# A change to a kernel

A Trainium2 kernel in Tile for eight cores. Each change is traced through the code before it is run; then its result is given, and at the end why.

## The inputs

From the reference program:

~~~python
kernel_name = 'mk_xattn_ffn_d1_seqx_r8_8928dd'
~~~

The reference program's inputs, by name, type and shape, before any split over the cores:

~~~text
x: bfloat16 [32, 128, 128]
ctx_2048: bfloat16 [32, 128, 256]
mask_BxS2_fk1: bfloat16 [32, 128]
L0_xattn_W_src: bfloat16 [256, 256]
L0_xattn_b_src: bfloat16 [256]
L0_xattn_W_tgt: bfloat16 [128, 128]
L0_xattn_b_tgt: bfloat16 [128]
L0_xattn_W_out: bfloat16 [128, 256]
L0_xattn_b_out: bfloat16 [128]
L0_ffn_gate_w: bfloat16 [8, 128]
L0_ffn_gate_b: bfloat16 [8]
L0_ffn_w0: bfloat16 [8, 256, 128]
L0_ffn_b0: bfloat16 [8, 256]
L0_ffn_w1: bfloat16 [8, 256, 128]
L0_ffn_b1: bfloat16 [8, 256]
L0_ffn_w2: bfloat16 [8, 128, 256]
L0_ffn_b2: bfloat16 [8, 128]
~~~

## The kernel

This version passes the check below.

~~~python
import contextlib
import concourse.bass as bass
import concourse.tile as tile
from concourse import mybir
from concourse.libnrt import (
    PhysicalAddress,
    get_dma_mask_from_physical,
    logical_to_physical_core_id,
)
from concourse.masks import make_identity
BF16 = mybir.dt.bfloat16
F16 = mybir.dt.float16
F32 = mybir.dt.float32
ACT = mybir.ActivationFunctionType
ALU = mybir.AluOpType
AX = mybir.AxisListType
CORES = ("core_a", "core_b", "hbm")
SHIFT = 3.5
LO, HI = 0.03125, 32768.0
NE = 8
WARM = 4
def input_shard_spec():
    return {
        "x": (CORES, None, None),
        "ctx_2048": (CORES, None, None),
        "mask_BxS2_fk1": (CORES, None),
        "L0_ffn_w0": (CORES, None, None),
        "L0_ffn_w1": (CORES, None, None),
        "L0_ffn_w2": (CORES, None, None),
        "L0_ffn_b0": (CORES, None),
        "L0_ffn_b1": (CORES, None),
    }
def kernel(tc, ins, outs):
    nc = tc.nc
    pe, dve, act, pool, sp = nc.tensor, nc.vector, nc.scalar, nc.gpsimd, nc.sync
    out = outs[0]
    x, ctxd, mask = ins["x"], ins["ctx_2048"], ins["mask_BxS2_fk1"]
    st = contextlib.ExitStack()
    with st:
        cst = st.enter_context(tc.sbuf_pool(name="cst", bufs=1))
        sb = st.enter_context(tc.sbuf_pool(name="sb", bufs=1))
        ps = st.enter_context(tc.psum_pool(name="ps", bufs=3))
        pss = st.enter_context(tc.psum_pool(name="pss", bufs=1))
        def psum(shape, dt=F32, name="pt"):
            return ps.tile(shape, dt, name=name, tag="pt")
        def bank(tag, shape, dt=F32):
            return pss.tile(shape, dt, name=tag, tag=tag)
        misc = bank("misc", [128, 512])
        wall = sb.tile([128, 8, 6, 128], F16, name="wall")
        bads = sb.tile([128, 8, 1], F32, name="bads")
        again = sb.tile([128, 8, 2, 256], BF16, name="again")
        every = sb.tile([128, 8, 2, 256], BF16, name="every")
        cc = st.enter_context(tc.collective(replica_groups=[list(range(8))], shared_outs=[wall[:], every[:], bads[:], again[:]], sems=7))
        blk = contextlib.ExitStack()
        blk.enter_context(tc.block(schedule_with_timeline_sim=True))
        marks = {}
        def mark(name, inst):
            marks[name] = inst
        def in_order(*names):
            for first, then in zip(names, names[1:]):
                tc.add_manual_dep(marks[then].ins, marks[first].ins.name, mybir.DependencyInfo(mybir.DependencyClass.NoSync, mybir.DependencyReason.DATA), reason="order")
        def stoke(n, tag, after):
            for _ in range(n):
                f = bank(tag, [128, 512])
                mm = pe.matmul(f[:], lhsT=ones2[:, 0:128], rhs=ones2[:], start=True, stop=True)
                tc.add_manual_dep(mm.ins, after.ins.name, mybir.DependencyInfo(mybir.DependencyClass.Sync, mybir.DependencyReason.DATA), reason="warm")
        xs = sb.tile([128, 2, 2, 128], BF16, name="xs")
        ctx = sb.tile([128, 4, 256], BF16, name="ctx")
        wtgt = sb.tile([128, 128], BF16, name="wtgt")
        wsrc = sb.tile([128, 2, 256], BF16, name="wsrc")
        mskr = sb.tile([128, 512], BF16, name="mskr")
        mrow = sb.tile([1, 512], BF16, name="mrow")
        maskp = sb.tile([128, 2, 2], BF16, name="maskp")
        maskf = sb.tile([128, 2, 2], F32, name="maskf")
        bqc = sb.tile([128, 1], BF16, name="bqc")
        w1n = sb.tile([128, 2, 128], BF16, name="w1n")
        w0n = sb.tile([128, 2, 128], BF16, name="w0n")
        w2n = sb.tile([128, 256], BF16, name="w2n")
        b1c = sb.tile([128, 2], BF16, name="b1c")
        b0c = sb.tile([128, 2], BF16, name="b0c")
        wout = sb.tile([128, 256], BF16, name="wout")
        bvc = sb.tile([128, 1], BF16, name="bvc")
        boutr = sb.tile([128, 128], BF16, name="boutr")
        gbb = sb.tile([128, 8], BF16, name="gbb")
        gws = sb.tile([8, 128], BF16, name="gws")
        b2s = sb.tile([8, 128], BF16, name="b2s")
        idf = cst.tile([128, 128], F32, name="idf")
        ones = cst.tile([128, 128], BF16, name="ones")
        ones2 = cst.tile([128, 512], BF16, name="ones2")
        shf = cst.tile([128, 1], F32, name="shf")
        eps = cst.tile([128, 1], F32, name="eps")
        mhalf = cst.tile([128, 4], F32, name="mhalf")
        sel = cst.tile([128, 2, 4, 32], BF16, name="sel")
        selk = cst.tile([128, 2, 4, 32], BF16, name="selk")
        hin = cst.tile([128, 8], F32, name="hin")
        e16 = cst.tile([1, 4, 32], BF16, name="e16")
        c16 = cst.tile([128, 1], F32, name="c16")
        lrow = cst.tile([128, 4, 32], BF16, name="lrow")
        x2f = sb.tile([128, 2, 256], F16, name="x2f")
        scr = sb.tile([128, 2], F32, name="scr")
        sp.dma_start(out=xs[:].rearrange("p a j d -> p a (j d)"),
                     in_=x[:, :, :].rearrange("b t d -> (b t) d").rearrange("(a p j) d -> p a (j d)", a=2, j=2))
        wsrcv = ins["L0_xattn_W_src"][:, :].rearrange("(c o) i -> o c i", c=2)
        mflat = mask[:, :].rearrange("b t -> (b t)")
        sp.dma_start(out=wsrc[:], in_=wsrcv)
        sp.dma_start(out=wtgt[:], in_=ins["L0_xattn_W_tgt"][:, :])
        sp.dma_start(out=ctx[:, 0:2], in_=ctxd[0:2, :, :].rearrange("b s i -> s b i"))
        with nc.allow_non_contiguous_dma(reason="small vectors"):
            mark("bqc", pool.dma_start(out=bqc[:], in_=ins["L0_xattn_b_tgt"][:].rearrange("(o c) -> o c", c=1)))
            sp.dma_start(out=maskp[:], in_=mflat.rearrange("(a p j) -> p a j", a=2, j=2))
            sp.dma_start(out=mrow[:], in_=mflat.rearrange("(o n) -> o n", o=1))
        sp.dma_start(out=ctx[:, 2:4], in_=ctxd[2:4, :, :].rearrange("b s i -> s b i"))
        sp.dma_start(out=wout[:], in_=ins["L0_xattn_W_out"][:, :])
        pool.memset(idf[:], 0.0)
        mark("idf", pool.affine_select(out=idf[:], in_=idf[:], compare_op=ALU.not_equal, fill=1.0, base=0, pattern=[[-1, 128]], channel_multiplier=1))
        dve.memset(ones2[:], 1.0)
        dve.memset(ones[:], 1.0)
        dve.memset(shf[:], -SHIFT)
        dve.memset(eps[:], 1e-5)
        dve.memset(mhalf[:], -0.5)
        dve.memset(sel[:], 0.0)
        dve.memset(e16[:], 0.0)
        dve.memset(e16[:, :, 16:17], 1.0)
        dve.memset(lrow[:], 1.0 / 128)
        dve.memset(lrow[:, :, 16:17], 0.0)
        dve.memset(boutr[:], 0.0)
        gwc = sb.tile([128, 128], F32, name="gwc")
        mark("gwc", pool.memset(gwc[:], 0.0))
        for i in range(WARM):
            pe.matmul(misc[:], lhsT=ones2[:, 0:128], rhs=ones2[:], start=True, stop=True)
        sp.dma_start(out=mskr[:], in_=mflat.rearrange("(o n) -> o n", o=1).to_broadcast([128, 512]))
        with nc.allow_non_contiguous_dma(reason="small vectors"):
            sp.dma_start(out=w1n[:], in_=ins["L0_ffn_w1"][0, :, :].rearrange("(p c) d -> p c d", c=2))
            sp.dma_start(out=w0n[:], in_=ins["L0_ffn_w0"][0, :, :].rearrange("(p c) d -> p c d", c=2))
            sp.dma_start(out=w2n[:], in_=ins["L0_ffn_w2"][0, :, :])
            mark("b1c", pool.dma_start(out=b1c[:], in_=ins["L0_ffn_b1"][0, :].rearrange("(p c) -> p c", c=2)))
            mark("b0c", pool.dma_start(out=b0c[:], in_=ins["L0_ffn_b0"][0, :].rearrange("(p c) -> p c", c=2)))
            mark("bvc", pool.dma_start(out=bvc[:], in_=ins["L0_xattn_b_src"][128:256].rearrange("(o c) -> o c", c=1)))
            sp.dma_start(out=boutr[0:1, :], in_=ins["L0_xattn_b_out"][:].rearrange("(o c) -> o c", o=1))
            sp.dma_start(out=gws[:], in_=ins["L0_ffn_gate_w"][:, :])
            sp.dma_start(out=gbb[:], in_=ins["L0_ffn_gate_b"][:].rearrange("(o c) -> o c", o=1).to_broadcast([128, 8]))
            sp.dma_start(out=b2s[:], in_=ins["L0_ffn_b2"][:, :])
        act.activation(scr[:, 0:1], shf[:], ACT.Exp)
        idv = idf[:].rearrange("p (g h i) -> p g h i", g=2, h=4)
        dve.reduce_sum(hin[:], idf[:].rearrange("p (h i) -> p h i", h=8), axis=AX.X)
        dve.reduce_sum(c16[:], idf[:].rearrange("p (h i) -> p i h", h=4)[:, 16, :], axis=AX.X)
        mark("sel", dve.tensor_copy(sel[:, :, :, 0:16], idv))
        mark("sel2", dve.tensor_copy(selk[:], sel[:]))
        mark("selk", dve.tensor_tensor(out=selk[:, :, :, 16], in0=hin[:].rearrange("p (g h) -> p g h", g=2), in1=bqc[:].rearrange("p (g h) -> p g h", h=1).to_broadcast([128, 2, 4]), op=ALU.mult))
        mark("maskf", act.copy(maskf[:], maskp[:]))
        idb = cst.tile([128, 128], BF16, name="idb")
        dve.tensor_copy(idb[:], idf[:])
        idh = cst.tile([128, 128], F16, name="idh")
        mark("idh", dve.tensor_copy(idh[:], idf[:]))
        idh2 = cst.tile([128, 128], F16, name="idh2")
        mark("idh2", dve.tensor_scalar(out=idh2[:], in0=idf[:], scalar1=0.5, scalar2=None, op0=ALU.mult))
        idh128 = cst.tile([128, 128], F16, name="idh128")
        mark("idh128", dve.tensor_scalar(out=idh128[:], in0=idf[:], scalar1=128.0, scalar2=None, op0=ALU.mult))
        def selw(t, g):
            return t[:, g].rearrange("p h i -> p (h i)")
        junk = sb.tile([128, 128], F32, name="junk")
        def center(dst, src, pref, n=128):
            nm = sb.tile([128, 1], F32, name=pref + "nm")
            mark(pref + "0", act.activation(junk[0:n], src, ACT.Copy, scale=-1.0 / 128, accum_out=nm[0:n]))
            mark(pref, act.activation(dst, src, ACT.Identity, bias=nm[0:n, 0:1]))
        mvs, rs = {}, {}
        def stats1(src, pref, j):
            if j == 0:
                mvs[pref] = sb.tile([128, 2, 2], F32, name=pref + "mv")
                rs[pref] = sb.tile([128, 2, 6], F32, name=pref + "bs")
            bn = dve.bn_stats(rs[pref][:, j, :], src[:, j, :])
            mark(f"{pref}bs{j}", bn)
        def stats2(pref, root=False):
            bs, mv = rs[pref], mvs[pref]
            for j in range(2):
                mark(f"{pref}ag{j}", dve.bn_aggr(mv[:, j, :], bs[:, j, :]))
            ve = sb.tile([128, 2], F32, name=pref + "ve")
            if root:
                act.activation(ve[:], mv[:, :, 1], ACT.Sqrt, bias=eps[:, 0:1])
                r = rs[pref] = sb.tile([128, 2], F32, name=pref + "r")
                dve.reciprocal(r[:], ve[:])
                return
            mark(pref + "ve", dve.tensor_scalar(out=ve[:], in0=mv[:, :, 1], scalar1=1e-5, scalar2=None, op0=ALU.add))
            r = rs[pref] = sb.tile([128, 2], F32, name=pref + "r")
            mark(pref + "r", pool.tensor_tensor(out=r[:], in0=ve[:], in1=mhalf[:, 0:2], op=ALU.pow))
        def stats(src, pref, root=False):
            for j in range(2):
                stats1(src, pref, j)
            stats2(pref, root)
        def normalize(eng, src, dst, pref):
            for j in range(2):
                nm = eng.tensor_scalar(out=dst[:, j, :], in0=src[:, j, :], scalar1=mvs[pref][:, j, 0:1], scalar2=rs[pref][:, j:j + 1], op0=ALU.subtract, op1=ALU.mult)
                if j == 0:
                    mark(pref + "n0", nm)
            mark(pref + "n", nm)
        xT = sb.tile([128, 2, 2, 128], BF16, name="xT")
        xp = sb.tile([128, 2, 2, 128], F32, name="xp")
        dg = sb.tile([128, 2, 2, 128], F16, name="dg")
        rmk = sb.tile([128, 2, 256], F32, name="rmk")
        wtc = sb.tile([128, 128], F16, name="wtc")
        qT = sb.tile([128, 2, 2, 2, 128], F16, name="qT")
        kT = sb.tile([128, 2, 2, 2, 128], F16, name="kT")
        ctxT = sb.tile([128, 2, 2, 256], BF16, name="ctxT")
        wqT = sb.tile([128, 2, 128], F16, name="wqT")
        wkT = sb.tile([128, 2, 2, 128], F16, name="wkT")
        et = sb.tile([128, 2, 4, 2, 2, 128], F16, name="et")
        pscs, pvs, prs = {}, {}, {}
        def ctx_half(a, eng):
            pct = psum([128, 2, 2, 128], BF16) if a else bank("psc1", [128, 2, 2, 128], BF16)
            for ic in range(2):
                for b in range(2):
                    mm = pe.transpose(pct[:, ic, b, :], ctx[:, 2 * a + b, ic * 128:(ic + 1) * 128], idb[:])
                    if ic + b == 0:
                        mark(f"ct{a}s", mm)
            mark(f"ct{a}", mm)
            mark(f"ctx{a}", eng(ctxT[:, a], pct[:].rearrange("p c b s -> p c (b s)")))
        def turn_x():
            pxt = psum([128, 2, 2, 128], BF16)
            for a in range(2):
                for j in range(2):
                    pe.transpose(pxt[:, a, j, :], xs[:, a, j, :], idb[:])
            mark("xT", dve.tensor_copy(xT[:], pxt[:]))
        e16r = e16[:].rearrange("o h i -> o (h i)")
        def row_scale(a):
            prb = misc[:, 256 * a:256 * a + 256].rearrange("c (j p) -> c j p", j=2)
            pe.matmul(prb, lhsT=e16r, rhs=mrow[:].rearrange("o (a p j) -> o a j p", a=2, j=2)[:, a], start=True, stop=False, skip_group_check=True)
            for j in range(2):
                mark(f"dg{a}{j}", (pool if j else dve).tensor_scalar(out=dg[:, a, j, :], in0=idh128[:], scalar1=rs[f"l1{a}"][:, j:j + 1], scalar2=maskf[:, a, j:j + 1], op0=ALU.mult, op1=ALU.mult))
                pe.matmul(prb[:, j, :], lhsT=lrow[:].rearrange("p h i -> p (h i)"), rhs=dg[:, a, j, :], start=False, stop=True, skip_group_check=True)
            mark(f"rm{a}", (act.copy if a else dve.tensor_copy)(rmk[:, a].rearrange("c (j p) -> c j p", j=2), prb))
        pqs = {}
        def q_half(a, scale=True):
            pq = pqs[a] = bank(f"psc{a}", [128, 2, 2, 128])
            for g in range(2):
                mm = pe.matmul(pq[:, g], lhsT=wqT[:, g, :], rhs=xT[:, a], start=True, stop=True)
                if g == 0:
                    mark(f"qmm{a}", mm)
            if scale:
                q_scale(a)
        def q_scale(a):
            pq = pqs[a]
            mark(f"q{a}", dve.scalar_tensor_tensor(out=qT[:, a], in0=pq[:], scalar=c16[:, 0:1], in1=rmk[:, a].rearrange("c (o j p) -> c o j p", o=1, j=2).to_broadcast([128, 2, 2, 128]), op0=ALU.add, op1=ALU.mult))
        def k_half(a, eng):
            pk = bank("psc0" if a else "psc3", [128, 2, 256])
            for g in range(2):
                for ic in range(2):
                    mm = pe.matmul(pk[:, g, :], lhsT=wkT[:, ic, g, :], rhs=ctxT[:, a, ic, :], start=ic == 0, stop=ic == 1)
                    if g + ic == 0:
                        mark(f"km{a}", mm)
            mark(f"k{a}", eng(kT[:, a].rearrange("p g b s -> p g (b s)"), pk[:]))
        def score_half(a):
            psc = pscs[a] = [bank(f"psc{h}", [128, 2, 2, 128]) for h in range(4)]
            for b, g, h in ([(b, g, h) for h in range(4) for b in range(2) for g in range(2)] if a else [(b, g, h) for b in range(2) for g in range(2) for h in range(4)]):
                mm = marks[f"s{a}"] = (pe.matmul(psc[h][:, b, g, :].rearrange("p (j t) -> p j t", j=2),
                                        lhsT=kT[32 * h:32 * h + 32, a, g, b, :],
                                        rhs=qT[32 * h:32 * h + 32, a, g, :, 64 * b:64 * b + 64],
                                        start=True, stop=True, skip_group_check=True))
                if b + g + h == 0:
                    mark(f"sm{a}", mm)
        def exp_half(a):
            for h in range(4):
                mm = act.activation(et[:, a, h].rearrange("p b g t -> p (b g t)"), pscs[a][h][:].rearrange("p b g t -> p (b g t)"), ACT.Exp, bias=shf[:, 0:1], scale=0.25)
                if h == 0:
                    mark(f"ex{a}", mm)
                mark(f"ex{a}e", mm)
        w1p = sb.tile([128, 2, 128], F16, name="w1p")
        w0p = sb.tile([128, 2, 128], F16, name="w0p")
        mine = sb.tile([128, 6, 128], F16, name="mine")
        def expert_fold(wp, wn, bc, pref):
            for c in range(2):
                mark(f"{pref}{c}", pool.tensor_tensor(out=wp[:, c, :], in0=wn[:, c, :], in1=wn[:, c, 127:128].to_broadcast([128, 128]), op=ALU.subtract))
            pool.tensor_copy(wp[:, :, 127], bc[:])
        def turn_w2():
            pw2 = psum([128, 2, 128], BF16)
            for c in range(2):
                mm = pe.transpose(pw2[:, c, :], w2n[:].rearrange("p (h c) -> p c h", c=2)[:, c, :], idb[:])
            mark("w2m", mm)
            mark("w2e", act.copy(mine[:, 4:6], pw2[:]))
        def turn_w01():
            pw = psum([128, 4, 128], F16)
            for c in range(2):
                pe.transpose(pw[:, c, :], w1p[:, c, :], idh[:])
            for c in range(2):
                pe.transpose(pw[:, 2 + c, :], w0p[:, c, :], idh[:])
            mark("w01e", act.copy(mine[:, 0:4], pw[:]))
        wvT = sb.tile([128, 2, 128], BF16, name="wvT")
        ind = sb.tile([128, 4], F32, name="ind")
        va = sb.tile([128, 4, 8, 17], F16, name="va")
        bvb = sb.tile([128, 128], BF16, name="bvb")
        woT = sb.tile([128, 128], BF16, name="woT")
        wocf = sb.tile([128, 128], F32, name="wocf")
        woh = sb.tile([128, 128], F16, name="woh")
        wol = sb.tile([128, 128], BF16, name="wol")
        gwT = sb.tile([128, 8], F32, name="gwT")
        woF = sb.tile([128, 128], F32, name="woF")
        def keep_mask():
            pind = psum([128, 4])
            for b in range(4):
                pe.matmul(pind[:, b:b + 1], lhsT=mskr[:, b * 128:(b + 1) * 128], rhs=idb[:, 0:1], start=True, stop=True, skip_group_check=True)
            mark("ind", dve.tensor_scalar(out=ind[:], in0=pind[:], scalar1=0.0, scalar2=None, op0=ALU.not_equal))
            pool.tensor_copy(va[:, :, :, 16], ind[:].rearrange("p (b h) -> p b h", h=1).to_broadcast([128, 4, 8]))
        def value_weights():
            pwt = psum([128, 2, 128], BF16)
            for ic in range(2):
                mm = pe.transpose(pwt[:, ic, :], wsrc[:, 1, ic * 128:(ic + 1) * 128], idb[:])
                if ic == 0:
                    mark("vw", mm)
            mark("wv", dve.tensor_copy(wvT[:], pwt[:]))
        def values_mm(a):
            pv = pvs[a] = misc[:, 256:512].rearrange("p (b d) -> p b d", b=2)
            for b in range(2):
                for ic in range(2):
                    mm = pe.matmul(pv[:, b, :], lhsT=ctxT[:, a, ic, 128 * b:128 * b + 128], rhs=wvT[:, ic, :], start=ic == 0, stop=ic == 1)
                    if b + ic == 0:
                        mark(f"pv{a}", mm)
        def values(a):
            mark(f"va{a}", dve.tensor_tensor(out=va[:, 2 * a:2 * a + 2, :, 0:16], in0=pvs[a].rearrange("p b (h i) -> p b h i", h=8),
                                             in1=ind[:, 2 * a:2 * a + 2].rearrange("p (b h i) -> p b h i", h=1, i=1).to_broadcast([128, 2, 8, 16]), op=ALU.mult))
        def out_weights():
            pwt2 = psum([128, 128], BF16)
            pe.transpose(pwt2[:], wout[:, 128:256], idb[:])
            mark("woT", dve.tensor_copy(woT[:], pwt2[:]))
            act.copy(woF[:], pwt2[:])
        def row_weights():
            pwc = psum([128, 128])
            mark("wocm", pe.transpose(pwc[:], wocf[:], idf[:]))
            mark("woh", dve.tensor_copy(woh[:], pwc[:]))
            mark("wol", dve.tensor_tensor(out=wol[:], in0=pwc[:], in1=woh[:], op=ALU.subtract))
        def rows_mm(a):
            pr = prs[a] = (bank("psc1", [128, 256]) if a else psum([128, 256]))[:].rearrange("p (j d) -> p j d", j=2)
            for j in range(2):
                mark(f"pr{a}{j}", pe.matmul(pr[:, j, :], lhsT=xT[:, a, j, :], rhs=woh[:], start=True, stop=False))
                pe.matmul(pr[:, j, :], lhsT=xT[:, a, j, :], rhs=wol[:], start=False, stop=True)
        def rows_half(a):
            for j in range(2):
                marks[f"xp{a}{j}"] = marks[f"xp{a}"] = (dve.scalar_tensor_tensor(out=xp[:, a, j, :], in0=prs[a][:, j, :], scalar=rs[f"l1{a}"][:, j:j + 1], in1=xs[:, a, j, :], op0=ALU.mult, op1=ALU.add))
        def gate_weights():
            center(gwc[0:8, :], gws[:], "gsum", 8)
            pgw = psum([128, 128])
            mark("pgw", pe.transpose(pgw[:], gwc[:], idf[:]))
            mark("gwT", dve.tensor_copy(gwT[:], pgw[:, 0:8]))
        rd = sb.tile([128, 2, 2, 8], F32, name="rd")
        u = sb.tile([128, 2, 2, 128], F32, name="u")
        uT = sb.tile([128, 2, 2, 128], F32, name="uT")
        x1 = sb.tile([128, 2, 2, 128], F32, name="x1")
        n2 = sb.tile([128, 2, 2, 128], F16, name="n2")
        x2T = sb.tile([128, 2, 2, 128], F32, name="x2T")
        gT = sb.tile([8, 2, 2, 128], F16, name="gT")
        gb = sb.tile([128, 2, 8, 256], F16, name="gb")
        xg = sb.tile([128, 2, 8, 256], F16, name="xg")
        lgs, tops, s12s, ges, ths, ggs = {}, {}, {}, {}, {}, {}
        dm = sb.tile([128, 2, 2, 8], F32, name="dm")
        okc = sb.tile([128, 32], BF16, name="okc")
        cnt = sb.tile([128, 1], F32, name="cnt")
        bad = sb.tile([128, 1], F32, name="bad")
        anybad = sb.tile([128, 1], mybir.dt.int32, name="anybad")
        def safe_check():
            mark("okc", dve.tensor_scalar(out=okc[:], in0=dm[:].rearrange("p a b h -> p (a b h)"), scalar1=HI, scalar2=None, op0=ALU.is_le))
            pf = psum([128, 32])
            pe.matmul(pf[:], lhsT=ones[:], rhs=okc[:], start=True, stop=True)
            dve.reduce_sum(cnt[:], pf[:], axis=AX.X)
            dve.tensor_scalar(out=bad[:], in0=cnt[:], scalar1=4096.0, scalar2=None, op0=ALU.not_equal)
        neg = sb.tile([128, 512], F32, name="neg")
        sm = sb.tile([128, 4, 128], F32, name="sm")
        qs = sb.tile([128, 128], F16, name="qs")
        rmx = sb.tile([128, 4], F32, name="rmx")
        ets = sb.tile([128, 4, 128], F16, name="ets")
        def true_max_half(a):
            for b in range(2):
                for g in range(2):
                    ngb = neg[:, 128 * (2 * a + b):128 * (2 * a + b) + 128].rearrange("p (h s) -> p h s", h=1)
                    dve.tensor_copy(qs[:].rearrange("c (j t) -> c j t", j=2), qT[:, a, g, :, 64 * b:64 * b + 64])
                    for h in range(4):
                        pr = bank(f"psc{h}", [128, 128])
                        pe.matmul(pr[:].rearrange("p (h s) -> p h s", h=1), lhsT=qs[32 * h:32 * h + 32, :], rhs=kT[32 * h:32 * h + 32, a, g, b, :], start=True, stop=True)
                        dve.tensor_tensor(out=sm[:, h:h + 1, :], in0=pr[:].rearrange("p (h s) -> p h s", h=1), in1=ngb, op=ALU.add)
                    dve.reduce_max(rmx[:], sm[:], axis=AX.X)
                    dve.tensor_scalar(out=rmx[:], in0=rmx[:], scalar1=-0.25, scalar2=None, op0=ALU.mult)
                    for h in range(4):
                        act.activation(ets[:, h, :], sm[:, h, :], ACT.Exp, bias=rmx[:, h:h + 1], scale=0.25)
                    prt = psum([128, 4, 128], F16)
                    for h in range(4):
                        pe.transpose(prt[:, h, :], ets[:, h, :], idh[:])
                    dve.tensor_copy(et[:, a, :, b, g, :], prt[:])
        def av_half(a, flag=True):
            pu = misc[:, 0:272].rearrange("p (b h i) -> p b h i", b=2, h=8)
            for b in range(2):
                for g in range(2):
                    for h in range(4):
                        mm = pe.matmul(pu[:, b, g * 4 + h, :], lhsT=et[:, a, h, b, g, :], rhs=va[:, 2 * a + b, g * 4 + h, :], start=True, stop=True, skip_group_check=True)
                        if b + g + h == 0:
                            mark(f"av{a}", mm)
            mark(f"av{a}e", mm)
            mark(f"rd{a}", dve.reciprocal(rd[:, a], pu[:, :, :, 16]))
            mark(f"u{a}", dve.tensor_tensor(out=u[:, a].rearrange("p b (h i) -> p (b h) i", h=8),
                              in0=pu[:, :, :, 0:16].rearrange("p b h i -> p (b h) i"),
                              in1=rd[:, a].rearrange("p b (h i) -> p (b h) i", i=1).to_broadcast([128, 16, 16]), op=ALU.mult))
            if flag:
                mark(f"dm{a}", dve.scalar_tensor_tensor(out=dm[:, a], in0=rd[:, a], scalar=LO * HI, in1=pu[:, :, :, 16], op0=ALU.mult, op1=ALU.max))
        pos = {}
        def po_half(a):
            po = pos[a] = psum([128, 2, 128])
            for j in range(2):
                pe.matmul(po[:, j, :], lhsT=bvb[:], rhs=woT[:], start=j == 0, stop=False, skip_group_check=True)
                mm = pe.matmul(po[:, j, :], lhsT=ones[:], rhs=boutr[:], start=False, stop=False, skip_group_check=True)
            mark(f"pb{a}", mm)
        def add_rows(a):
            mark(f"x1{a}", dve.tensor_tensor(out=x1[:, a], in0=pos[a][:], in1=xp[:, a], op=ALU.add))
        def ut_half(a, eng):
            put = psum([128, 2, 128])
            for b in range(2):
                mm = pe.transpose(put[:, b, :], u[:, a, b, :], idf[:])
                if b == 0:
                    mark(f"uTT{a}", mm)
            mark(f"uTT{a}e", mm)
            mark(f"uT{a}", eng(uT[:, a].rearrange("c j (b p) -> c b j p", b=2), put[:].rearrange("c b (j p) -> c b j p", j=2)))
        def proj_half(a, eng):
            po_half(a)
            ut_half(a, eng)
        def proj2_half(a):
            po = pos[a]
            for j in range(2):
                mm = pe.matmul(po[:, j, :], lhsT=uT[:, a, j, :], rhs=woF[:], start=False, stop=True, skip_group_check=True)
                if j == 0:
                    mark(f"pu{a}", mm)
                mark(f"pu{a}e", mm)
        def raw_half(a, eng):
            pct = psum([128, 2, 128])
            for j in range(2):
                mark(f"xrT{a}", pe.transpose(pct[:, j, :], x1[:, a, j, :], idf[:]))
            mark(f"x2T{a}", eng(x2T[:, a], pct[:]))
        def trans_half(a):
            pnt = psum([128, 2, 128], F16)
            for j in range(2):
                mark(f"tr{a}", pe.transpose(pnt[:, j, :], n2[:, a, j, :], idh[:]))
            mark(f"x2f{a}", dve.tensor_copy(x2f[0:127, a].rearrange("c (j p) -> c j p", j=2), pnt[0:127]))
        def gate_logits(a):
            pl = psum([128, 2, 8])
            for j in range(2):
                mm = pe.matmul(pl[:, j, :], lhsT=x2T[:, a, j, :], rhs=gwT[:], start=True, stop=True)
            mark(f"lgm{a}", mm)
            lg = lgs[a] = sb.tile([128, 2, 8], F32, name=f"lg{a}")
            for j in range(2):
                mark(f"lg{a}", dve.scalar_tensor_tensor(out=lg[:, j, :], in0=pl[:, j, :], scalar=rs[f"l2{a}"][:, j:j + 1], in1=gbb[:], op0=ALU.mult, op1=ALU.add))
        def gate_top(a):
            lg = lgs[a]
            top = tops[a] = sb.tile([128, 2, 8], F32, name=f"top{a}")
            for j in range(2):
                mark(f"top{a}", dve.max(top[:, j, :], lg[:, j, :]))
        def gate_sum(a):
            lg, top = lgs[a], tops[a]
            s12 = s12s[a] = sb.tile([128, 2, 1], F32, name=f"s12{a}")
            dve.tensor_tensor(out=s12[:], in0=top[:, :, 0:1], in1=top[:, :, 1:2], op=ALU.add)
            ge = ges[a] = sb.tile([128, 2, 8], F32, name=f"ge{a}")
            dve.tensor_tensor(out=ge[:], in0=lg[:], in1=top[:, :, 1:2].to_broadcast([128, 2, 8]), op=ALU.is_ge)
        def gate_tanh(a):
            lg = lgs[a]
            ce = sb.tile([128, 2, 8], F32, name=f"ce{a}")
            mark(f"ce{a}", dve.scalar_tensor_tensor(out=ce[:], in0=s12s[a][:].to_broadcast([128, 2, 8]), scalar=-0.5, in1=lg[:], op0=ALU.mult, op1=ALU.add))
            th = ths[a] = sb.tile([128, 2, 8], F32, name=f"th{a}")
            mark(f"th{a}", act.activation(th[:], ce[:], ACT.Tanh))
        def gate2_half(a):
            gg = ggs[a] = sb.tile([128, 2, 8], F16, name=f"gg{a}")
            mark(f"gg{a}", dve.scalar_tensor_tensor(out=gg[:], in0=ths[a][:], scalar=1.0, in1=ges[a][:], op0=ALU.add, op1=ALU.mult))
        def weigh(a, ep, eng):
            mark(f"w{a}{ep}", eng.tensor_tensor(
                out=xg[:, a, 2 * ep:2 * ep + 2], in0=gb[:, a, 2 * ep:2 * ep + 2],
                in1=x2f[:, a].rearrange("c (e n) -> c e n", e=1).to_broadcast([128, 2, 256]), op=ALU.mult))
        def spread(a, ep, eng, tag="pt", evac=None, direct=False):
            gg = ggs[a]
            pg = psum([128, 2, 2, 128]) if tag == "pt" else bank(tag, [128, 2, 2, 128])
            for i in range(2):
                for j in range(2):
                    mark(f"sp{a}{ep}", pe.matmul(pg[:, i, j, :], lhsT=gg[:, j, 2 * ep + i:2 * ep + i + 1].to_broadcast([128, 128]), rhs=idh2[:], start=True, stop=True))
            if direct:
                mark(f"w{a}{ep}", dve.tensor_tensor(out=xg[:, a, 2 * ep:2 * ep + 2], in0=pg[:].rearrange("p e j n -> p e (j n)"), in1=x2f[:, a].rearrange("c (e n) -> c e n", e=1).to_broadcast([128, 2, 256]), op=ALU.mult))
                return
            mark(f"gb{a}{ep}", (evac or act.copy)(gb[:, a, 2 * ep:2 * ep + 2].rearrange("p e (j n) -> p e j n", j=2), pg[:]))
            weigh(a, ep, eng)
        rows = [nc.dram_tensor(f"gate_rows{a}", [8, 256], F16) for a in range(2)]
        def deal(a, e0):
            sp.dma_start(out=rows[a][:, :], in_=gT[:, a].rearrange("e j n -> e (j n)"))
            sp.dma_start(out=gb[:, a, e0:8], in_=rows[a][e0:8, :].rearrange("(o e) n -> o e n", o=1).to_broadcast([128, 8 - e0, 256]))
        def gtrans(a):
            pgt = psum([8, 2, 128], F16)
            for j in range(2):
                pe.transpose(pgt[:, j, :], ggs[a][:, j, :], idh[:])
            mark(f"gT{a}", dve.tensor_scalar(out=gT[:, a], in0=pgt[:], scalar1=0.5, scalar2=None, op0=ALU.mult))
        y = sb.tile([128, 2, 2, 128], BF16, name="y")
        sl = sb.tile([128, 2, 8, 512], F16, name="sl")
        ag = sb.tile([128, 2, 8, 2, 256], F16, name="ag")
        paccs = {}
        def up(a, e, tag=None):
            p1 = psum([128, 512]) if tag == "pt" else bank(tag or f"psc{e % 2}", [128, 512])
            for c in range(2):
                mm = pe.matmul(p1[:, c * 256:(c + 1) * 256], lhsT=wall[:, e, c, :], rhs=x2f[:, a], start=True, stop=True)
            marks[f"up{a}{e}"] = mm
            mark(f"sl{a}{e}", act.activation(sl[:, a, e, :], p1[:], ACT.Silu))
        p0s = sb.tile([128, 8, 512], F16, name="p0s")
        def gated(a, e, tag=None, split=False, muler=dve):
            p0 = psum([128, 512]) if tag == "pt" else bank(tag or f"psc{2 + e % 2}", [128, 512])
            for c in range(2):
                mark(f"gm{a}{e}", pe.matmul(p0[:, c * 256:(c + 1) * 256], lhsT=wall[:, e, 2 + c, :], rhs=xg[:, a, e, :], start=True, stop=True))
            if split:
                mark(f"ps{a}{e}", act.copy(p0s[:, e, :], p0[:]))
            mark(f"ag{a}{e}", muler.tensor_tensor(out=ag[:, a, e].rearrange("p c n -> p (c n)"), in0=p0s[:, e, :] if split else p0[:], in1=sl[:, a, e, :], op=ALU.mult))
        def down(a, e, clear=False):
            if e == 7:
                for j in range(2):
                    pe.matmul(paccs[a][:, j, :], lhsT=gT[:, a, j, :], rhs=b2s[:], start=False, stop=False, skip_group_check=True)
            if e == 0:
                paccs[a] = misc[:, 256 * a:256 * a + 256].rearrange("p (j n) -> p j n", j=2)
            for c in range(2):
                for j in range(2):
                    mark(f"dn{a}{e}", pe.matmul(paccs[a][:, j, :], lhsT=ag[:, a, e, c, j * 128:(j + 1) * 128], rhs=wall[:, e, 4 + c, :], start=clear and c == 0 and j == 0, stop=e == 7 and c == 1, skip_group_check=True))
        def finish_half(a):
            dve.tensor_tensor(out=y[:, a], in0=paccs[a], in1=x1[:, a], op=ALU.add)
        stats(xs[:, 0], "l10")
        turn_x()
        center(wtc[:], wtgt[:], "wtc")
        pwk = bank("psc0", [128, 2, 2, 128])
        for ic in range(2):
            for g in range(2):
                mark("wkm", pe.matmul(pwk[:, ic, g, :], lhsT=wsrc[:, 0, ic * 128:(ic + 1) * 128], rhs=selw(selk, g), start=True, stop=True))
        mark("wk", act.copy(wkT[:], pwk[:]))
        ctx_half(0, dve.tensor_copy)
        pwq = bank("psc2", [128, 2, 128])
        for g in range(2):
            pe.matmul(pwq[:, g, :], lhsT=wtc[:], rhs=selw(sel, g), start=True, stop=True)
        act.copy(wqT[:], pwq[:])
        row_scale(0)
        q_half(0)
        k_half(0, act.copy)
        stats(xs[:, 1], "l11")
        ctx_half(1, dve.tensor_copy)
        row_scale(1)
        center(wocf[:], wout[:, 0:128], "woc")
        value_weights()
        keep_mask()
        score_half(0)
        exp_half(0)
        out_weights()
        row_weights()
        values_mm(0)
        values(0)
        expert_fold(w1p, w1n, b1c, "f1")
        expert_fold(w0p, w0n, b0c, "f0")
        turn_w01()
        turn_w2()
        k_half(1, dve.tensor_copy)
        q_half(1)
        mark("bvb", pool.tensor_copy(bvb[:], bvc[:, 0:1].to_broadcast([128, 128])))
        mark("x2m", pool.memset(x2f[:], 1.0))
        in_order("idf", "bqc", "b1c")
        in_order("bqc", "b0c")
        in_order("bqc", "bvc")
        in_order("bqc", "gwc")
        in_order("l10r", "dg01", "l11r", "dg11", "f10", "f11", "f00", "f01", "bvb", "x2m")
        in_order("sel2", "l10bs0", "l10bs1", "l10ag0", "l10ag1", "l10ve", "selk", "l11bs0", "l11bs1", "l11ag0", "dg00", "l11ag1", "xT", "l11ve", "ctx0", "rm0", "dg10", "q0", "wv", "ctx1", "ind", "woT", "woh", "wol", "va0", "k1", "q1")
        in_order("ex0e", "w01e")
        in_order("ex0e", "w2e")
        in_order("wkm", "ct0s")
        in_order("selk", "idh")
        in_order("selk", "idh2")
        in_order("wtc", "maskf", "wk")
        in_order("rm1", "ex0")
        in_order("s0", "wocm", "pv0", "km1", "qmm1")
        in_order("k0", "rm1")
        blk.close()
        for k, (c0, c1) in enumerate(((0, 4), (4, 6))):
            inc = cc.remote_dma_broadcast_einops(wall[:, :, c0:c1], mine[:, c0:c1], remote_sem=cc.sems[6 * k], repeat="R p c d -> S p R c d")
            cc.wait_inc(cc.sems[6 * k], inc, acquire=[wall[:, :, c0:c1]])
        blk.enter_context(tc.block(schedule_with_timeline_sim=True))
        av_half(0)
        rows_mm(0)
        score_half(1)
        po_half(0)
        ut_half(0, dve.tensor_copy)
        exp_half(1)
        rows_half(0)
        proj2_half(0)
        values_mm(1)
        values(1)
        rows_mm(1)
        gate_weights()
        act.activation(scr[:, 1:2], et[:, 1, 3, 1, 1, 127:128], ACT.Silu)
        add_rows(0)
        stats(x1[:, 0], "l20")
        stoke(1, "psc0", marks["x10"])
        raw_half(0, dve.tensor_copy)
        rows_half(1)
        av_half(1)
        po_half(1)
        ut_half(1, act.copy)
        gate_logits(0)
        normalize(dve, x1[:, 0], n2[:, 0], "l20")
        trans_half(0)
        gate_top(0)
        gate_sum(0)
        gate_tanh(0)
        gate2_half(0)
        up(0, 0)
        up(0, 1, "psc2")
        gtrans(0)
        deal(0, 4)
        up(0, 2, "pt")
        spread(0, 0, dve, "psc3", direct=True)
        spread(0, 1, dve, "psc1", direct=True)
        up(0, 3, "psc2")
        proj2_half(1)
        gated(0, 0, "psc3")
        up(0, 4, "psc0")
        gated(0, 1, "psc1")
        add_rows(1)
        stats(x1[:, 1], "l21")
        raw_half(1, act.copy)
        up(0, 5, "pt")
        gated(0, 2, "psc2")
        normalize(dve, x1[:, 1], n2[:, 1], "l21")
        gate_logits(1)
        down(0, 0, True)
        gated(0, 3, "psc3")
        trans_half(1)
        gate_top(1)
        gate_sum(1)
        gate_tanh(1)
        gate2_half(1)
        down(0, 1)
        up(0, 6, "psc1")
        down(0, 2)
        up(0, 7, "psc0")
        weigh(0, 3, pool)
        up(1, 0, "psc0")
        up(1, 1, "psc1")
        gtrans(1)
        deal(1, 6)
        weigh(0, 2, dve)
        up(1, 2, "psc2")
        spread(1, 0, dve)
        gated(0, 4, "psc3")
        spread(1, 1, dve)
        gated(0, 5, "psc0", split=True, muler=pool)
        down(0, 3)
        up(1, 3, "psc1")
        gated(0, 6, "psc2")
        down(0, 4)
        gated(1, 0, "psc3")
        spread(1, 2, dve)
        up(1, 4, "psc1")
        gated(0, 7, "psc0", split=True, muler=pool)
        down(0, 6)
        gated(1, 1, "psc2")
        up(1, 5, "psc1")
        down(1, 0)
        safe_check()
        gated(1, 2, "psc3")
        down(0, 5)
        up(1, 6, "psc0")
        down(1, 1)
        gated(1, 3, "psc2", split=True, muler=pool)
        up(1, 7, "psc1")
        down(0, 7)
        weigh(1, 3, dve)
        finish_half(0)
        gated(1, 4, "psc3")
        down(1, 2)
        gated(1, 5, "pt", split=True)
        gated(1, 6, "psc0")
        down(1, 4)
        down(1, 3)
        gated(1, 7, "psc1")
        down(1, 5)
        down(1, 6)
        down(1, 7)
        finish_half(1)
        in_order("u0", "xp0", "uT0", "va1", "x10")
        in_order("x10", "l20bs0")
        in_order("av0e", "sm1", "uTT0")
        in_order("s1", "pu0")
        in_order("pu0e", "pr10")
        in_order("pu0e", "pgw", "xrT0")
        in_order("av1e", "pb1")
        in_order("pb1", "uTT1")
        in_order("sp01", "up03")
        in_order("l21ve", "ag00")
        in_order("ce0", "gg0")
        in_order("th0", "sl00")
        in_order("x11", "l21bs0")
        in_order("gg1", "okc")
        in_order("gg1", "ag04")
        in_order("sl07", "th1", "sl10")
        in_order("gT1", "ag04")
        blk.close()
        inc = cc.remote_dma_broadcast_einops(bads[:], bad[:], remote_sem=cc.sems[3], repeat="R p f -> S p R f")
        cc.wait_inc(cc.sems[3], inc, acquire=[bads[:]])
        orow = out[:, :, :].rearrange("b t d -> (b t) d").rearrange("(r a p j) d -> p r a (j d)", r=8, a=2, j=2)
        def gather(slot, dst, eng, engines):
            for arm in tc.SwitchCoreId(engines, n=256):
                rank = arm.logical % 8
                p0id = logical_to_physical_core_id(arm.logical - rank, arm.node_id_4, trn_type="TRN2")
                pa = PhysicalAddress.from_phys(p0id, node_id=arm.node_id_4)
                m = get_dma_mask_from_physical(int(arm) % 128, p0id)
                if rank:
                    for a in range(2):
                        cc.remote_dma(dst[:, rank, a, :], y[:, a].rearrange("p j d -> p (j d)"), remote_sem=cc.sems[slot + a], pid=pa.pnc, routing_id=pa.rid, dma_engine_mask=m)
                else:
                    tot = 0
                    for r in range(1, 8):
                        pr = logical_to_physical_core_id(arm.logical + r, arm.node_id_4, trn_type="TRN2")
                        tot += bin(get_dma_mask_from_physical(pr, p0id)).count("1")
                    cc.wait_entry_barrier(synchronizes=[dst[:]])
                    for a in range(2):
                        cc.wait_inc(cc.sems[slot + a], tot, acquire=[dst[:, :, a, :]])
                    for a in range(2):
                        eng.dma_start(out=orow[:, 0, a, :], in_=y[:, a].rearrange("p j d -> p (j d)"))
                        eng.dma_start(out=orow[:, 1:8, a, :], in_=dst[:, 1:8, a, :])
        gather(1, every, sp, [mybir.EngineType.Pool, mybir.EngineType.SP])
        dve.reduce_max(anybad[:], bads[:].rearrange("p r o -> p (r o)"), axis=AX.X)
        flag = nc.values_load(anybad[0:1, 0:1], engines=(mybir.EngineType.Pool, mybir.EngineType.Activation, mybir.EngineType.PE, mybir.EngineType.DVE))
        with tc.If(flag != 0, preferred_fallthrough_block=False):
            dve.tensor_scalar(out=neg[:], in0=mskr[:], scalar1=0.0, scalar2=-1e30, op0=ALU.is_equal, op1=ALU.mult)
            for a in range(2):
                true_max_half(a)
                av_half(a, False)
                proj_half(a, dve.tensor_copy)
                proj2_half(a)
                add_rows(a)
                stats(x1[:, a], f"l2{a}")
                raw_half(a, act.copy)
                normalize(dve, x1[:, a], n2[:, a], f"l2{a}")
                trans_half(a)
                gate_logits(a)
                gate_top(a)
                gate_sum(a)
                gate_tanh(a)
                gate2_half(a)
                gtrans(a)
                for e in range(8):
                    if e % 2 == 0:
                        spread(a, e // 2, dve)
                    up(a, e)
                    gated(a, e)
                    down(a, e, e == 0)
                finish_half(a)
            gather(4, again, pool, [mybir.EngineType.Pool])
~~~

## The check

Each version is built for the chip and then run in the instruction-level simulator with its race detector on. The run must end, and the outputs must be finite and agree with the reference within bounds. A version can fail by a data race, a semaphore race, a deadlock, NaN or inf, wrong values, a read of memory that it has not written, or a refusal by the build. The simulator fills memory that was never written with NaN and refuses most reads of bytes that still belong to an earlier tile. Tile gives a tile its slot at its first write; tiles of one tag take their slots in the order in which the code first writes them, while other ready work may be reordered; a deadlock over slots is found when the kernel is built.

## Change 1, to the kernel above

~~~diff
--- before.py
+++ after.py
@@ -327,7 +327,7 @@
             mark("woh", dve.tensor_copy(woh[:], pwc[:]))
             mark("wol", dve.tensor_tensor(out=wol[:], in0=pwc[:], in1=woh[:], op=ALU.subtract))
         def rows_mm(a):
-            pr = prs[a] = (bank("psc1", [128, 256]) if a else psum([128, 256]))[:].rearrange("p (j d) -> p j d", j=2)
+            pr = prs[a] = (bank("psc0", [128, 256]) if a else psum([128, 256]))[:].rearrange("p (j d) -> p j d", j=2)
             for j in range(2):
                 mark(f"pr{a}{j}", pe.matmul(pr[:, j, :], lhsT=xT[:, a, j, :], rhs=woh[:], start=True, stop=False))
                 pe.matmul(pr[:, j, :], lhsT=xT[:, a, j, :], rhs=wol[:], start=False, stop=True)
@@ -578,17 +578,17 @@
         ut_half(0, dve.tensor_copy)
         exp_half(1)
         rows_half(0)
-        proj2_half(0)
         values_mm(1)
         values(1)
         rows_mm(1)
+        rows_half(1)
         gate_weights()
+        proj2_half(0)
         act.activation(scr[:, 1:2], et[:, 1, 3, 1, 1, 127:128], ACT.Silu)
         add_rows(0)
         stats(x1[:, 0], "l20")
         stoke(1, "psc0", marks["x10"])
         raw_half(0, dve.tensor_copy)
-        rows_half(1)
         av_half(1)
         po_half(1)
         ut_half(1, act.copy)
@@ -673,19 +673,16 @@
         down(1, 6)
         down(1, 7)
         finish_half(1)
-        in_order("u0", "xp0", "uT0", "va1", "x10")
-        in_order("x10", "l20bs0")
-        in_order("av0e", "sm1", "uTT0")
-        in_order("s1", "pu0")
-        in_order("pu0e", "pr10")
-        in_order("pu0e", "pgw", "xrT0")
+        in_order("u0", "xp0", "uT0", "va1", "xp10", "xp11", "gwT", "x10", "l20bs0", "l20ve", "x2T0", "rd1", "u1", "l20n0", "l20n", "lg0", "top0", "x2f0", "gg0", "x11", "l21bs0")
+        in_order("av0e", "sm1", "uTT0", "pv1", "pr10", "pgw", "pu0")
+        in_order("pu0e", "xrT0", "av1")
         in_order("av1e", "pb1")
-        in_order("pb1", "uTT1")
+        in_order("lgm0", "uTT1")
         in_order("sp01", "up03")
         in_order("l21ve", "ag00")
         in_order("ce0", "gg0")
         in_order("th0", "sl00")
-        in_order("x11", "l21bs0")
+        in_order("th0", "sl01")
         in_order("gg1", "okc")
         in_order("gg1", "ag04")
         in_order("sl07", "th1", "sl10")
~~~

### Trace

1. The diff, in order.
 - `rows_mm`: the half-1 tile moves from tag `psc1` to tag `psc0`, [128, 256] fp32, one bank.
 - Second block: `proj2_half(0)` moves from after `rows_half(0)` to after `gate_weights()`; `rows_half(1)` moves from after `raw_half(0, ...)` to directly after `rows_mm(1)`.
 - Orders: one long VectorE chain from `u0` to `l21bs0`; TensorE chains `av0e, sm1, uTT0, pv1, pr10, pgw, pu0` and `pu0e, xrT0, av1`; `pb1, uTT1` becomes `lgm0, uTT1`; `x11, l21bs0` joins the long chain; `th0, sl01` is added; `s1, pu0` and `pu0e, pr10` are dropped. No semaphore, DMA or shape changes.

2. Names first. Does every new mark exist when `in_order` runs? `xp10` and `xp11` come from `marks[f"xp{a}{j}"]` with a=1. `l20n0` and `l20n` come from `normalize`, `l20ve` from `stats2`, `x2T0` from `raw_half(0)`, `rd1` and `u1` from `av_half(1)`, `lg0`, `top0`, `x2f0`, `gg0` from their half-0 calls, and `gwT`, `pgw`, `pv1`, `lgm0`, `sl01` from theirs. All are marked before the orders, and the calls inside the `If` come later, so they cannot overwrite them. This closes.

3. Tag `psc0` in the second block. Writers in code order: `score_half(1)` h=0, `rows_mm(1)`, `stoke(1, "psc0", ...)`, then `up(0, 0)`, whose default is `psc{e % 2}` = `psc0`. Can `rows_mm(1)` get the slot? The score tile is read by `exp_half(1)` at h=0, which is written before `rows_mm(1)` and needs nothing from it. The row tile is read by `xp10` and `xp11`, and `xp11` precedes `x10` in the VectorE chain, while the stoke matmul depends on `x10`. So the row tile is released before the stoke needs the bank. Size is 256 × 4 = 1024 bytes, within a 2 KiB bank. Operands are a TensorE write to PSUM and a VectorE read with one PSUM tensor input, `prs[a]`; `xs` is in SBUF and the scalar is a pointer. This closes.

4. Does the moved `proj2_half(0)` still meet its operands? It accumulates into `pos[0]`, opened by `po_half(0)` with `start=j == 0`, and reads `uT[:, 0]` written by `uT0` and `woF` from the first block. `add_rows(0)` still follows it. The TensorE chain puts `pgw` ahead of `pu0`. The transpose `pgw` needs a `pt` slot, considered next.

5. Tag `pt` has `bufs=3`. First writes in this block, in code order, up to `trans_half(0)`:
 - #1 `rows_mm(0)`
 - #2 `po_half(0)`
 - #3 `put` of `ut_half(0)`
 - #4 `pgw` of `gate_weights`
 - #5 `pct` of `raw_half(0)`
 - #6 `po_half(1)`
 - #7 `put` of `ut_half(1)`
 - #8 `pl` of `gate_logits(0)`
 - #9 `pnt` of `trans_half(0)`.
 Slot supply for #4: #1 is released by `xp0` and #3 by `uT0`, neither of which waits for `pgw`; VectorE has `xp0`, `uT0` ahead of `gwT`. So #4 finds a slot while #2 stays open, and `pu0` after `pgw` does not lock. #5 takes the other free slot. #6 takes the slot of #2 after `x10`, or that of #4 after `gwT`. Slot counts to here suffice.

6. Tile #7 against #8. The new order is `in_order("lgm0", "uTT1")`. In `in_order`, the later name gets the dependency on the earlier, so `uTT1` waits for `lgm0`. What are these two instructions? In `ut_half`, `if b == 0: mark(f"uTT{a}", mm)` marks the first transpose into `put`; it is the first write of #7. In `gate_logits`, `mark(f"lgm{a}", mm)` comes after the loop over j, so `lgm0` is the j=1 matmul into `pl`, tile #8; it comes after the first write of #8, the j=0 matmul.
 Is the code order changed so that `gate_logits(0)` is called first? The second hunk ends with `av_half(1)`, `po_half(1)`, `ut_half(1, act.copy)` as context, and the next unchanged line is `gate_logits(0)`. Tile #7 is therefore written before tile #8 in the code. Both come from `psum(...)`, which uses `tag="pt"` for each.
 Tiles of one tag are first written in code order, so the first write of #8 waits for `uTT1`. Chain: `uTT1` waits for `lgm0`; `lgm0` writes `pl`, whose slot comes only at its first write; that first write waits for `uTT1`. This is a closed loop.

7. Could something break the loop? Question one: would spare slots help? The loop is about order, not about the count, so even three free slots leave #8 behind #7. Question two: could #8 keep to another tag? `gate_logits` has `pl = psum([128, 2, 8])`, which is `pt`. Question three: is the edge harmless because it is `NoSync`? It still orders scheduling on TensorE, so `uTT1` cannot be placed before `lgm0`. Question four: did the old line have the same shape? `in_order("pb1", "uTT1")` ordered `po_half(1)` (#6) before #7, in agreement with the code, so it closed no loop. The loop stays.

8. The other new orders, briefly. The VectorE chain puts `rd1`, `u1` after `x2T0`, and `xrT0` precedes `av1` on TensorE; `xrT0` needs `x10` and not `av1`, so that part runs forward. `lg0` after `l20n` needs `lgm0`, which needs `x2T0` and `gwT`, both earlier in the chain. `x2f0` before `gg0` needs the transpose into #9, which comes after #8 and so also falls behind the loop. `x11` needs `pu1`, which needs `uT1` and so `uTT1`, again behind the loop. `th0` before `sl01` is forward on ScalarE: `th0` needs `ce0`, which comes from `lg0` and `s12`, and `up(0, 1)` writes `psc2`, not `pt`.

9. Memory overlap in `misc`. `values_mm(1)` writes columns 256:512 and `av_half(0)` used 0:272, an overlap of columns 256 to 271 in one tile. `u0` and `dm0` read it before `pv1` in the code, and Tile tracks accesses of one tile. The Trainium skill's PSUM page warns that two engines in one bank and quadrant collide; within a tile, Tile serialises same-bank pairs of two engines. No race is added here.

10. Weighing. The data paths, the new bank and the operand legality hold. The one fault is the loop between `uTT1`, `lgm0` and the order of `pt` tiles #7 and #8. It rests on no timing, so it is met on every schedule, and it is met while the block is being scheduled, before any value is computed. The forecast is a deadlock over slots reported when the kernel is built.

Verdict before the run: it deadlocks (chance of passing: 4 in 100).

### Result

The version deadlocked.

~~~text
concourse.bass_interp.DeadlockException: Deadlock detected!
Core 0, ins I-532, InstMatmult from kernel.py::412 deadlocked waiting for instruction I-537, InstMatmult from kernel.py::440 to start in instruction I-532
Core 0, ins I-533, InstMatmult from kernel.py::412 deadlocked waiting for instruction I-532, InstMatmult from kernel.py::412 to start in instruction I-533
Core 0, ins I-534, InstTensorCopy from kernel.py::416 deadlocked waiting for instruction I-532, InstMatmult from kernel.py::412 to complete in instruction I-534
Core 0, ins I-534, InstTensorCopy from kernel.py::416 deadlocked waiting for instruction I-533, InstMatmult from kernel.py::412 to complete in instruction I-534
Core 0, ins I-536, InstMatmult from kernel.py::440 deadlocked waiting for instruction I-532, InstMatmult from kernel.py::412 to start in instruction I-536
Core 0, ins I-537, InstMatmult from kernel.py::440 deadlocked waiting for instruction I-532, InstMatmult from kernel.py::412 to start in instruction I-537
Core 0, ins I-537, InstMatmult from kernel.py::440 deadlocked waiting for instruction I-536, InstMatmult from kernel.py::440 to start in instruction I-537
Core 0, ins I-539, InstTensorScalarPtr from kernel.py::444 deadlocked waiting for instruction I-536, InstMatmult from kernel.py::440 to complete in instruction I-539
Core 0, ins I-539, InstTensorScalarPtr from kernel.py::444 deadlocked waiting for instruction I-537, InstMatmult from kernel.py::440 to complete in instruction I-539
Core 0, ins I-539, InstTensorScalarPtr from kernel.py::444 deadlocked waiting for instruction I-532, InstMatmult from /op
~~~

## Why change 1 failed

Another version passed the same check. Against the failing version:

~~~diff
--- before.py
+++ after.py
@@ -590,9 +590,9 @@
         stoke(1, "psc0", marks["x10"])
         raw_half(0, dve.tensor_copy)
         av_half(1)
+        gate_logits(0)
         po_half(1)
         ut_half(1, act.copy)
-        gate_logits(0)
         normalize(dve, x1[:, 0], n2[:, 0], "l20")
         trans_half(0)
         gate_top(0)
~~~

The fault is the new edge `in_order("lgm0", "uTT1")` against the order of the calls. `in_order` makes its later name depend on the earlier, so `uTT1`, the b=0 transpose in `ut_half(1, act.copy)`, waits for `lgm0`, the j=1 matmul of `gate_logits(0)`.

Both `put` and `pl` come from `psum(...)`, tag "pt". In the code `ut_half(1, act.copy)` precedes `gate_logits(0)`, and tiles of one tag are first written in code order, a rule stated with the check. So `pl` waits for the first write of `put`.

The message shows the cycle: I-532, a matmult at the line of I-533, waits for I-537 to start, and I-536 and I-537 wait for I-532 to start. Counted from the first hunk's header, line 412 is the `pe.transpose` of `ut_half` and line 440 the `pe.matmul` of `gate_logits`, so I-532 and I-533 are the two transposes, and I-536 and I-537 the two gate matmuls. The waits printed for I-533, I-534 and I-539 lead into the cycle.

The repair moves `gate_logits(0)` before `po_half(1)`, so `pl` precedes both `po` and `put` in the tag, and the edge then agrees with the code order. This cures the cycle; it does not hide it.

On a chip. The build stops while the instructions are being ordered, so no program exists and nothing reaches a chip.

The trace in hindsight. The forecast was right. Step 6 decided it: it set the direction of the new edge against the first writes of two "pt" tiles, and step 7 ruled out spare slots and another tag. The recount of step 5 holds: of the "pt" tiles, `put` of `ut_half(1)` is seventh and `pl` eighth. Step 9's overlap of columns 256 to 271 also holds. The result settles that the edge binds although it is `NoSync`. The passing version keeps the `psc0` move of step 3 and the reordered calls of step 4, so they build and pass there.

To carry over. When an ordering edge is added that makes the first write of one tile wait for a write of another tile of the same tag, check that it points the same way as the order in which the code first writes those tiles.
